# Rescheduling of start-up and tail work across Pool, Scalar, Vector and Tensor queues in the fused cross-attention and expert-attention kernel

A Trainium2 kernel in raw Bass, reviewed for correctness before it was run.

## The reference

~~~python
import numpy as np
import jax
import jax.numpy as jnp
def _softmax(x, axis=-1):
    return jax.nn.softmax(x, axis=axis)
def _gelu(x):
    return jax.nn.gelu(x, approximate=True)
def _silu(x):
    return jax.nn.silu(x)
def _sigmoid(x):
    return jax.nn.sigmoid(x)
def _layernorm(x, axis=-1, eps=1e-05):
    m = jnp.mean(x, axis=axis, keepdims=True)
    v = jnp.var(x, axis=axis, keepdims=True)
    return (x - m) / jnp.sqrt(v + eps)
def _scatter_add(tgt, idx, src, axis=0):
    return tgt.at[idx].add(src)
def _segment_sum(src, seg, n):
    return jax.ops.segment_sum(src, seg, n)
kernel_name = 'mk_flamingo_gated_d1_seqx_r2_9a1a53'
def setup_inputs(seed: int=0):
    np.random.seed(seed)
    _w = jnp.asarray
    def _rec_inputs():
        import jax
        import jax.numpy as jnp
        _rk = jax.random.key(seed)
        x = 7.22e-05 + 1 * jax.random.normal(jax.random.fold_in(_rk, 1), (8, 512, 512), jnp.float32)
        _lenS = 512 - jax.random.randint(jax.random.fold_in(_rk, 7), (8,), 0, max(1, 512 // 4) + 1, jnp.int32)
        _lenS2 = 512 - jax.random.randint(jax.random.fold_in(_rk, 8), (8,), 0, max(1, 512 // 4) + 1, jnp.int32)
        _ctx_1024P = jax.random.normal(jax.random.fold_in(_rk, 11), (8, 16, 512), jnp.float32)
        _ctx_1024c = jax.random.dirichlet(jax.random.fold_in(_rk, 511), 0.3 * jnp.ones((16,), jnp.float32), (8, 512))
        _ctx_1024t = jnp.einsum('bsk,bkd->bsd', _ctx_1024c, _ctx_1024P)
        _ctx_1024t = _ctx_1024t * jax.lax.rsqrt(jnp.mean(jnp.square(_ctx_1024t)) + 1e-12) * 0.953939
        ctx_1024 = -0.000514642 + 1.00011 * (_ctx_1024t + 0.3 * jax.random.normal(jax.random.fold_in(_rk, 611), (8, 512, 512), jnp.float32))
        _g = jax.random.normal(jax.random.fold_in(_rk, 9001), (2, 1), jnp.float32)
        _g = jnp.sign(_g) * jnp.maximum(jnp.abs(_g), 1.0) + (_g == 0) * 1.0
        g_xattn = _g[0]
        g_ffn = _g[1]
        return (x, ctx_1024, g_xattn, g_ffn)
    x, ctx_1024, g_xattn, g_ffn = _rec_inputs()
    def _L0_xattn_setup():
        import jax, jax.numpy as jnp
        import numpy as np
        B, L_ENC, L_DEC, D = (16, 256, 128, 512)
        key = jax.random.key(seed)
        k1, k2, k3, k4, k5, k6 = jax.random.split(key, 6)
        encoder_hc = jax.random.normal(k1, (B, L_ENC, D), dtype=jnp.float32)
        decoder_hq = jax.random.normal(k2, (B, L_DEC, D), dtype=jnp.float32)
        w_sim = jax.random.normal(k3, (3 * D,), dtype=jnp.float32) * 0.02
        b_sim = jax.random.normal(k4, (1,), dtype=jnp.float32) * 0.02
        W_qv = jax.random.normal(k5, (4 * D, D), dtype=jnp.float32) * 0.02
        b_qv = jax.random.normal(k6, (D,), dtype=jnp.float32) * 0.02
        return {'encoder_hc': encoder_hc, 'decoder_hq': decoder_hq, 'w_sim': w_sim, 'b_sim': b_sim, 'W_qv': W_qv, 'b_qv': b_qv}
    _L0_xattn_all = _L0_xattn_setup()
    _L0_xattn_in = {k: v for k, v in _L0_xattn_all.items() if k in ('w_sim', 'b_sim', 'W_qv', 'b_qv')}
    del _L0_xattn_all
    def _L0_ffn_setup():
        import jax, jax.numpy as jnp
        import numpy as np
        B, T, D = (4, 1024, 512)
        H, DH, E, SEL = (8, 64, 5, 2)
        def _topk_mask(logits, k):
            _, idx = jax.lax.top_k(logits, k)
            return jnp.sum(jax.nn.one_hot(idx, logits.shape[-1], dtype=logits.dtype), axis=-2)
        key = jax.random.key(seed)
        ks = jax.random.split(key, 7)
        s = 0.02
        x = jax.random.normal(ks[0], (B, T, D), dtype=jnp.float32)
        Wq = jax.random.normal(ks[1], (D, H * DH), dtype=jnp.float32) * s
        Wk = jax.random.normal(ks[2], (D, H * DH), dtype=jnp.float32) * s
        Ws = jax.random.normal(ks[3], (D, H * E), dtype=jnp.float32) * s
        Wd = jax.random.normal(ks[4], (D, H * E), dtype=jnp.float32) * s
        Wv = jax.random.normal(ks[5], (E, D, DH), dtype=jnp.float32) * s
        Wo = jax.random.normal(ks[6], (E, DH, D), dtype=jnp.float32) * s
        return {'x': x, 'Wq': Wq, 'Wk': Wk, 'Ws': Ws, 'Wd': Wd, 'Wv': Wv, 'Wo': Wo}
    _L0_ffn_all = _L0_ffn_setup()
    _L0_ffn_in = {k: v for k, v in _L0_ffn_all.items() if k in ('Wq', 'Wk', 'Ws', 'Wd', 'Wv', 'Wo')}
    del _L0_ffn_all
    return {'x': x, 'ctx_1024': ctx_1024, 'g_xattn': g_xattn, 'g_ffn': g_ffn, 'L0_xattn_w_sim': _L0_xattn_in['w_sim'], 'L0_xattn_b_sim': _L0_xattn_in['b_sim'], 'L0_xattn_W_qv': _L0_xattn_in['W_qv'], 'L0_xattn_b_qv': _L0_xattn_in['b_qv'], 'L0_ffn_Wq': _L0_ffn_in['Wq'], 'L0_ffn_Wk': _L0_ffn_in['Wk'], 'L0_ffn_Ws': _L0_ffn_in['Ws'], 'L0_ffn_Wd': _L0_ffn_in['Wd'], 'L0_ffn_Wv': _L0_ffn_in['Wv'], 'L0_ffn_Wo': _L0_ffn_in['Wo']}
def reference(x, ctx_1024, g_xattn, g_ffn, L0_xattn_w_sim, L0_xattn_b_sim, L0_xattn_W_qv, L0_xattn_b_qv, L0_ffn_Wq, L0_ffn_Wk, L0_ffn_Ws, L0_ffn_Wd, L0_ffn_Wv, L0_ffn_Wo):
    import jax
    import jax.numpy as jnp
    def _L0_xattn_ref(encoder_hc, decoder_hq, w_sim, b_sim, W_qv, b_qv):
        import jax, jax.numpy as jnp
        import numpy as np
        B, L_ENC, L_DEC, D = (16, 256, 128, 512)
        d = encoder_hc.shape[-1]
        w1, w2, w3 = (w_sim[:d], w_sim[d:2 * d], w_sim[2 * d:])
        Sim = (encoder_hc @ w1)[:, :, None] + (decoder_hq @ w2)[:, None, :] + jnp.einsum('bid,bjd->bij', encoder_hc * w3, decoder_hq) + b_sim[0]
        A = jax.nn.softmax(Sim, axis=2)
        hq_hat = jnp.einsum('bij,bjd->bid', A, decoder_hq)
        Batt = jax.nn.softmax(jnp.max(Sim, axis=2), axis=1)
        hc_bar = jnp.einsum('bi,bid->bd', Batt, encoder_hc)[:, None, :]
        hc_hat = jnp.broadcast_to(hc_bar, encoder_hc.shape)
        feats = jnp.concatenate([encoder_hc, hq_hat, encoder_hc * hq_hat, encoder_hc * hc_hat], axis=-1)
        hcq = feats @ W_qv + b_qv
        return hcq
    def _L0_ffn_ref(x, Wq, Wk, Ws, Wd, Wv, Wo):
        import jax, jax.numpy as jnp
        import numpy as np
        B, T, D = (4, 1024, 512)
        H, DH, E, SEL = (8, 64, 5, 2)
        def _topk_mask(logits, k):
            _, idx = jax.lax.top_k(logits, k)
            return jnp.sum(jax.nn.one_hot(idx, logits.shape[-1], dtype=logits.dtype), axis=-2)
        e, d, dh = Wv.shape
        h = Wq.shape[1] // dh
        b, t, _ = x.shape
        scale = dh ** (-0.5)
        q = (x @ Wq).reshape(b, t, h, dh).transpose(0, 2, 1, 3)
        k = (x @ Wk).reshape(b, t, h, dh).transpose(0, 2, 1, 3)
        gl_v = (x @ Ws).reshape(b, t, h, e)
        wv = _topk_mask(gl_v, SEL) * jax.nn.sigmoid(gl_v)
        xv = jnp.einsum('btd,edk->btek', x, Wv)
        v = jnp.einsum('bthe,btek->bhtk', wv, xv)
        scores = jnp.einsum('bhid,bhjd->bhij', q * scale, k)
        probs = jax.nn.softmax(scores, axis=-1)
        attn = jnp.einsum('bhij,bhjd->bihd', probs, v)
        gl_o = (x @ Wd).reshape(b, t, h, e)
        mask_o = _topk_mask(gl_o, SEL)
        out = jnp.einsum('bthe,bthk,ekd->btd', mask_o, attn, Wo)
        return out
    x = x + jnp.tanh(g_xattn[0]) * _L0_xattn_ref(_layernorm(x, axis=-1), ctx_1024, L0_xattn_w_sim, L0_xattn_b_sim, L0_xattn_W_qv, L0_xattn_b_qv)
    x = x + jnp.tanh(g_ffn[0]) * _L0_ffn_ref(_layernorm(x, axis=-1), L0_ffn_Wq, L0_ffn_Wk, L0_ffn_Ws, L0_ffn_Wd, L0_ffn_Wv, L0_ffn_Wo)
    return x
_drawn_inputs = setup_inputs
def setup_inputs(seed=0):
    import zlib
    import numpy as np
    out = dict(_drawn_inputs(seed))
    spreads = {}
    factors = {'L0_xattn_b_qv': 3.763,
     'L0_ffn_Wq': 8.0,
     'L0_ffn_Wk': 8.0,
     'L0_ffn_Ws': 5.314,
     'L0_ffn_Wd': 2.969}
    for name, (base, spread) in spreads.items():
        noise = np.random.default_rng([zlib.crc32(name.encode()), seed]).standard_normal(out[name].shape)
        drawn = base * np.exp(spread * noise) if base else spread * noise
        out[name] = jnp.asarray(drawn.astype(out[name].dtype))
    for name, factor in factors.items():
        out[name] = (out[name] * factor).astype(out[name].dtype)
    return out
~~~

## The kernel before

This version passed the check below.

Parts that the change does not touch are left out, as marked.

~~~python
from contextlib import ExitStack
from dataclasses import dataclass
import concourse.bass as bass
from concourse import mybir
F32 = mybir.dt.float32
F32R = mybir.dt.float32r
I32 = mybir.dt.int32
BF16 = mybir.dt.bfloat16
ALU = mybir.AluOpType
ACT = mybir.ActivationFunctionType
AX_X = mybir.AxisListType.X
P = 128
EPS = 1e-5
PASSES = ((0, 0), (0, 1), (1, 0))
def mean_rstd(dve, part, stats, size, mean, work, rstd, done, count):
    both, diff, var, guess = work[:, 0:2], work[:, 2], work[:, 3], work[:, 4]
    def written(n):
        dve.wait_ge(done, count + n)
    if part == 0:
        by_kind = stats.rearrange("p t k -> p k t")
        dve.tensor_tensor(both, by_kind[:, 1:3], by_kind[:, 4:6], ALU.add).then_inc(done, 1)
        dve.tensor_tensor(diff, by_kind[:, 1], by_kind[:, 4], ALU.subtract).then_inc(done, 1)
# ... lines 23 to 45 left out
ROOT_PARTS = 14
ROOT_STEPS = 17
# ... lines 48 to 77 left out
def cross_attention(nc, block, both, x, ctx, ctx_t, g_xattn, w_sim, w_sim_cols, b_sim, w_qv, b_qv, x1, w_vsd, wq, wk):
    B, T, D = x.shape
    NT, ND = T // P, D // P
    assert NT == ND == 4
    with ExitStack() as mem:
        def sb(name, shape, dt=F32):
            return mem.enter_context(nc.sbuf_tensor(name, shape, dt))
        def sem(name):
            return mem.enter_context(nc.semaphore(name))
# ... lines 87 to 124 left out
        ps_f = mem.enter_context(nc.psum_tensor("ps_f", [P, 2, D], F32))
        ps_s = mem.enter_context(nc.psum_tensor("ps_s", [P, 2, T], F32))
        ps_h = mem.enter_context(nc.psum_tensor("ps_h", [P, 2, T], F32))
        ps_t = mem.enter_context(nc.psum_tensor("ps_t", [P, 4, P], F32))
        ps_b = mem.enter_context(nc.psum_tensor("ps_b", [P, T], F32))
# ... lines 130 to 219 left out
        def _(sp):
            def load_x(b, second=False):
                for t in range(NT):
                    if second:
# ... lines 224 to 227 left out
            def load_ctx_t(b):
                for k in range(ND):
                    sp.wait_ge(et_ps, b * NT + k + 1)
                    sp.wait_ge(ew1_ready, b * NT + k + 1)
                    sp.dma_start(stage[:, k, :], of(ct_dram, b)[:, k, :]).then_inc(slot_loaded[k], 16)
            def load_ctx(b):
# ... lines 234 to 247 left out
            def store(b, t):
                sp.wait_ge(x1_ready, b * NT + t + 1)
                sp.dma_start(of(x1_dram, b)[:, t, :], x_sb[:, t, :]).then_inc(x1_stored, 16)
            def next_loads(b, more):
                load_ctx_t(b + 1)
                load_ctx(b + 1)
# ... lines 254 to 286 left out
            sp.dma_start(stage[:], of(x1_dram, 0)).then_inc(ahead_loaded, 16)
            sp.wait_ge(wec_ready, B * ND)
            sp.dma_start(we_raw[:, :, 0:w_vsd.shape[1]], w_vsd.rearrange("(k p) n -> p k n", p=P)).then_inc(both.wx_loaded, 16)
            sp.dma_start(wc_raw[:], wq.rearrange("(k p) n -> p k n", p=P)).then_inc(both.wq_loaded, 16)
            sp.wait_ge(wec_lo, B * ND)
            sp.dma_start(tmp[:], wk.rearrange("(k p) n -> p k n", p=P)).then_inc(both.wk_loaded, 16)
            for t in range(NT):
                store(B - 1, t)
        @block.gpsimd
        def _(pool):
# ... lines 297 to 308 left out
            def row_lo(b, k):
                pool.wait_ge(et_hi, b * ND + k + 1)
                take_lo(pool, e_t2, k, e_t).then_inc(et_lo, 1)
            def rows_lo(b):
                for k in range(ND):
                    row_lo(b, k)
            def first_row_lo(t, copies):
                cols = slice(t * P, (t + 1) * P)
                pool.wait_ge(et_hi, copies)
                pool.tensor_tensor(e_t2[:, 1, :, cols], e_t[:, :, cols], e_t2[:, 0, :, cols].bitcast(F32),
                                   ALU.subtract).then_inc(et_lo, 1)
            def scaled_lo(b, k):
                pool.wait_ge(eh_hi, b * ND + k + 1)
                take_lo(pool, eh_t2, k, tmp).then_inc(eh_lo, 1)
            def rest(b):
                for k in range(ND):
# ... lines 325 to 328 left out
                if t == 0:
                    pool.wait_ge(bias_ready, 1)
                    pool.wait_ge(res_loaded, b * 16 + 16)
                pool.tensor_tensor(x_sb[:, t, :], x_sb[:, t, :], bias_row[:], ALU.add).then_inc(xb_ready, 1)
            pool.wait_ge(es_lo, NT - 1)
            ctx_lo(0, True, (0, 1))
            pool.wait_ge(es_lo, NT)
            ctx_lo(0, True, (2, 3))
            weight_lo(wh, wh_raw, 0, (0, 1, 2))
            pool.wait_ge(newton, 2 * ROOT_STEPS)
            weight_lo(wh, wh_raw, 0, (3,))
            weight_lo(weh, weh_raw, ND, range(ND))
            scaled_lo(0, 0)
            scaled_lo(0, 1)
            scaled_lo(0, 2)
            first_row_lo(0, 3)
            scaled_lo(0, 3)
            first_row_lo(3, 4)
            pool.wait_ge(wec_ready, ND)
            add_bias(0, 0)
            add_bias(0, 1)
            add_bias(0, 2)
            ctx_lo(1)
            add_bias(0, NT - 1)
            rows_lo(1)
            with pool.Fori(0, B - 2) as b:
                rest(b + 1)
                ctx_lo(b + 2)
                add_bias(b + 1, NT - 1)
                rows_lo(b + 2)
            rest(B - 1)
            add_bias(B - 1, NT - 1)
            for k in range(ND):
                pool.wait_ge(both.wq_hi, k + 1)
                take_lo(pool, c_t2, k, wc_raw).then_inc(both.wq_lo, 1)
        turned_e = [ps_t[:]] + [bank.rearrange("p (k t) -> p k t", k=ND) for bank in (ps_s[:, 0, :], ps_s[:, 1, :], ps_b[:])]
        turned_a = [ps_t[:], ps_h[:, 1, :].rearrange("p (k t) -> p k t", k=ND)]
        first_turned = [ps_t[:]] + [bank.rearrange("p (k t) -> p k t", k=ND)
                                    for bank in (ps_f[:, 0, :], ps_f[:, 1, :], ps_h[:, 0, :])]
        turned_y = [ps_h[:, 0, :], ps_s[:, 0, :], ps_s[:, 1, :], ps_t[:].rearrange("p k t -> p (k t)")]
        @block.scalar
        def _(act):
            def copy_e(b, t, first=False):
                act.wait_ge(et_ps, b * NT + t + 1)
                act.activation(e_t[:, :, t * P:(t + 1) * P], first_turned[t] if first else turned_e[t],
                               ACT.Copy).then_inc(et_copied, 1)
            def first_scaled(t):
# ... lines 376 to 382 left out
            def first_scaled_hi(t):
                cols = slice(t * P, (t + 1) * P)
                act.wait_ge(es_ready, t + 1)
                act.activation(es_t2[:, 0, :, cols], tmp[:, :, cols], ACT.Copy).then_inc(es_hi, 1)
            def ctx_t_hi(b, k, first):
                cast_hi(act, c_t2, k, ctx_t_source(act, b, k, first)).then_inc(ct_hi, 1)
            def scaled_e_hi(b, k):
                act.wait_ge(es_ready, b * ND + k + 1)
                act.activation(es_t2[:, 0, k, :], tmp[:, k, :], ACT.Copy).then_inc(es_hi, 1)
            def ctx_hi(b, first, tiles=range(NT)):
                for t in tiles:
# ... lines 394 to 398 left out
            def rows_hi(b, tiles):
                for k in tiles:
                    act.activation(e_t2[:, 0, k, :], e_t[:, k, :], ACT.Copy).then_inc(et_hi, 1)
            def first_row_hi(t):
                cols = slice(t * P, (t + 1) * P)
                act.activation(e_t2[:, 0, :, cols], e_t[:, :, cols], ACT.Copy).then_inc(et_hi, 1)
            def softmax_exp(b, t):
                act.wait_ge(nmax_ready, b * NT + t + 1)
# ... lines 407 to 410 left out
            def probs_hi(b, t):
                act.wait_ge(at_ps, b * NT + t + 1)
                act.activation(a_t2[:, 0, :, t * P:(t + 1) * P], turned_a[t % 2], ACT.Copy).then_inc(at_hi, 1)
            def normalise(b, t):
                act.wait_ge(rden_ready, b * NT + t + 1)
                act.activation(a_sb[:, t % 2, :], a_sb[:, t % 2, :], ACT.Copy, scale=rden[:, t:t + 1]).then_inc(a_ready, 1)
# ... lines 417 to 426 left out
            def weighted_row(b):
                act.wait_ge(shares_ready, b * ND + ND)
                act.wait_ge(rtot_ready, b + 1)
                act.activation(hc[:], shares[:], ACT.Copy, scale=rtot[:, 0:1]).then_inc(hc_ready, 1)
            def attended(b, first, more):
                if not first:
                    row_weights(b)
                    act.wait_ge(feat_ps, b * NT)
                    rows_hi(b, range(ND))
                for k in range(ND):
                    act.wait_ge(ht_ps, b * ND + k + 1)
                    act.activation(h_t2[:, 0, k, :], ps_h[:, k % 2, :], ACT.Copy).then_inc(ht_hi, 1)
                    if first and k == 1:
                        row_weights(b)
                    act.wait_ge(eh_ready, b * ND + k + 1)
                    act.activation(eh_t2[:, 0, k, :], tmp[:, k, :], ACT.Copy).then_inc(eh_hi, 1)
                    if not first and k == 0:
                        weighted_row(b)
# ... lines 445 to 452 left out
                for k in range(ND):
                    act.wait_ge(wec_ready, b * ND + k + 1)
                    act.activation(wec[:, 0, k, :], tmp[:, k, :], ACT.Copy).then_inc(wec_hi, 1)
                    if more and k in (1, 2):
                        if k == 1:
# ... lines 458 to 467 left out
            def first_softmax():
# ... lines 469 to 477 left out
                ctx_hi(0, True, (0, 1))
                softmax_exp(0, 0)
                copy_e(0, 1, True)
                first_scaled(2)
                first_scaled_hi(2)
                first_scaled_hi(3)
                normalise(0, 0)
                softmax_exp(0, 1)
                copy_e(0, 2, True)
                normalise(0, 1)
                copy_e(0, 3, True)
                ctx_hi(0, True, (2,))
                probs_hi(0, 0)
                softmax_exp(0, 2)
                ctx_hi(0, True, (3,))
                normalise(0, 2)
                weights_hi(wh, wh_raw, wh_loaded, (0, 1))
                softmax_exp(0, 3)
                probs_hi(0, 1)
                normalise(0, 3)
                probs_hi(0, 2)
                probs_hi(0, 3)
                weights_hi(wh, wh_raw, wh_loaded, (2, 3))
                first_row_hi(1)
                first_row_hi(2)
                weights_hi(weh, weh_raw, weh_loaded, range(ND))
            first_softmax()
            attended(0, True, True)
            with act.Fori(0, B - 2) as b:
                front(b + 1)
                softmax(b + 1)
                attended(b + 1, False, True)
            front(B - 1)
            softmax(B - 1)
            attended(B - 1, False, False)
            act.wait_ge(ahead_loaded, 16)
            act.wait_ge(x1_newton, ROOT_STEPS + 1)
            for t in range(NT):
# ... lines 516 to 530 left out
        def _(dve):
# ... lines 532 to 548 left out
            def first_normalise(t):
                dve.wait_ge(newton if t >= 2 else first_newton, ROOT_STEPS)
                dve.tensor_scalar(e_sb[:, t, :], e_sb[:, t, :], mean[:, t:t + 1], rstd[:, t:t + 1],
                                  ALU.subtract, ALU.mult).then_inc(e_ready, 1)
            def normalise_x(b, t):
                if t == 0:
                    dve.wait_ge(newton, b * ROOT_STEPS + ROOT_STEPS)
                dve.tensor_scalar(e_sb[:, t, :], e_sb[:, t, :], mean[:, t:t + 1], rstd[:, t:t + 1],
                                  ALU.subtract, ALU.mult).then_inc(e_ready, 1)
            def row_dot(b, t):
                dve.wait_ge(e_ready, b * NT + t + 1)
                if t >= 2:
                    dve.wait_ge(ew1_ready, b * NT + t - 1)
                dve.tensor_tensor_reduce(out=junk[:, t % 2, :], in0=e_sb[:, t, :], in1=w1_row[:], scale=1.0,
                                         scalar=0.0, op0=ALU.mult, op1=ALU.add,
                                         accum_out=ew1[:, t:t + 1]).then_inc(ew1_ready, 1)
            def ctx_t_lo(b, k, first):
                dve.wait_ge(ct_hi, b * ND + k + 1)
                take_lo(dve, c_t2, k, x_sb if first else stage).then_inc(ct_lo, 1)
            def scaled_e(b, k):
                dve.wait_ge(wec_lo, b * ND - ND + k + 1)
                dve.tensor_scalar(tmp[:, k, :], e_t[:, k, :], w3_col[:, k:k + 1], w2_col[:, k:k + 1],
                                  ALU.mult, ALU.add).then_inc(es_ready, 1)
            def scaled_e_lo(b, k):
                dve.wait_ge(es_hi, b * ND + k + 1)
                take_lo(dve, es_t2, k, tmp).then_inc(es_lo, 1)
            def first_scaled(t):
                dve.wait_ge(et_ps, t + 1)
# ... lines 577 to 582 left out
            def first_scaled_lo(t):
                cols = slice(t * P, (t + 1) * P)
                dve.wait_ge(es_ready, t + 1)
                dve.wait_ge(es_hi, t + 1)
                dve.tensor_tensor(es_t2[:, 1, :, cols], tmp[:, :, cols], es_t2[:, 0, :, cols].bitcast(F32),
                                  ALU.subtract).then_inc(es_lo, 1)
            def first_row_lo(t, copies):
                cols = slice(t * P, (t + 1) * P)
                dve.wait_ge(et_hi, copies)
                dve.tensor_tensor(e_t2[:, 1, :, cols], first_turned[t], e_t2[:, 0, :, cols].bitcast(F32),
                                  ALU.subtract).then_inc(et_lo, 1)
            def row_dots(b):
                for t in range(NT):
                    row_dot(b, t)
                bias_dots(b)
            def first_dots():
                dve.wait_ge(ew1_ready, NT)
                dve.wait_ge(dots_loaded, 2 * 16)
                dve.tensor_scalar(ew1[:], ps_b[:, 0:NT], bsim_col[:, 0:1], None, ALU.add).then_inc(ew1_biased, 1)
            def bias_dots(b):
                dve.wait_ge(ew1_ready, b * NT + NT)
                dve.tensor_scalar(ew1[:], ew1[:], bsim_col[:, 0:1], None, ALU.add).then_inc(ew1_biased, 1)
            def front(b):
                row_dots(b)
                dve.wait_ge(et_copied, b * NT + NT)
                scaled_e(b, 0)
                for k in range(ND):
                    if k + 1 < ND:
                        scaled_e(b, k + 1)
                    if k == 0:
                        residual(b - 1, 0)
                    ctx_t_lo(b, k, False)
                    scaled_e_lo(b, k)
                residual(b - 1, 1)
                x1_row_stats(b - 1, 0)
                x1_row_stats(b - 1, 1)
            def row_max(b, t):
                dve.wait_ge(s_ready, b * NT + t + 1)
                dve.tensor_reduce(nmax[:, t:t + 1], ps_s[:, t % 2, :], AX_X, ALU.max, negate=True).then_inc(
                    nmax_ready, 1)
            def invert(b, t):
                dve.wait_ge(a_exp, b * NT + t + 1)
                dve.reciprocal(rden[:, t:t + 1], den[:, t:t + 1]).then_inc(rden_ready, 1)
            def normalise(b, t):
                invert(b, t)
                dve.wait_ge(rden_ready, b * NT + t + 1)
                dve.tensor_scalar(a_sb[:, t % 2, :], a_sb[:, t % 2, :], rden[:, t:t + 1], None,
                                  ALU.mult).then_inc(a_ready, 1)
            def probs_lo(b, t):
                dve.wait_ge(at_hi, b * NT + t + 1)
                dve.tensor_tensor(a_t2[:, 1, :, t * P:(t + 1) * P], turned_a[t % 2],
                                  a_t2[:, 0, :, t * P:(t + 1) * P].bitcast(F32), ALU.subtract).then_inc(at_lo, 1)
            def row_totals(b):
                dve.wait_ge(nmax_ready, b * NT + NT)
                dve.wait_ge(ew1_biased, b + 1)
                dve.scalar_tensor_tensor(mtot[:], nmax[:], -1.0, ew1[:], ALU.mult, ALU.add).then_inc(totals_ready, 1)
            def first_softmax():
# ... lines 640 to 681 left out
                for part in range(ROOT_PARTS):
                    root(1, part)
            def softmax(b, more):
                def next_root(parts):
                    if more:
# ... lines 687 to 698 left out
                probs_lo(b, 1)
                residual(b - 1, 2)
                row_max(b, 3)
                x1_row_stats(b - 1, 2)
                next_root(range(7))
                normalise(b, 3)
                row_totals(b)
                next_root(range(7, ROOT_PARTS))
                probs_lo(b, 2)
                probs_lo(b, 3)
            def row_share(b, k):
                dve.tensor_tensor_reduce(out=junk[:, k % 2, :], in0=e_t[:, k, :], in1=ps_b[:], scale=1.0, scalar=0.0,
                                         op0=ALU.mult, op1=ALU.add, accum_out=shares[:, k:k + 1]).then_inc(shares_ready, 1)
            def row_shares(b, tiles):
                for k in tiles:
                    if k == 0:
                        dve.wait_ge(bexp_ready, b + 1)
                        dve.reciprocal(rtot[:], btot[:]).then_inc(rtot_ready, 1)
                    if k >= 2:
                        dve.wait_ge(shares_ready, b * ND + k - 1)
                    row_share(b, k)
            def row_weights_max(b):
                dve.wait_ge(totals_turned, b + 1)
                dve.tensor_reduce(ngmax[:], ps_b[:], AX_X, ALU.max, negate=True).then_inc(ngmax_ready, 1)
            def attended(b, first, more):
                if not first:
                    row_weights_max(b)
                    row_shares(b, (0,))
                    residual(b - 1, NT - 1)
                    x1_row_stats(b - 1, NT - 1)
                    row_shares(b, range(1, ND - 1))
                for k in range(ND):
                    if first and k == 1:
                        row_weights_max(b)
                    dve.wait_ge(ht_hi, b * ND + k + 1)
                    dve.tensor_tensor(h_t2[:, 1, k, :], ps_h[:, k % 2, :], h_t2[:, 0, k, :].bitcast(F32),
                                      ALU.subtract).then_inc(ht_lo, 1)
                    dve.tensor_tensor(tmp[:, k, :], ps_h[:, k % 2, :], e_t[:, k, :], ALU.mult).then_inc(eh_ready, 1)
                    if not first and k == 0:
                        row_shares(b, (ND - 1,))
                    if first and k < 2:
                        first_row_lo(1 + k, 1 + k)
                    if more and k < ND - 1:
                        normalise_x(b + 1, k)
                if first:
                    row_shares(b, range(ND))
                if more:
                    normalise_x(b + 1, ND - 1)
                dve.wait_ge(wraw_loaded, 2 * 16)
                for k in range(ND + 1):
                    if k < ND:
                        dve.wait_ge(hc_ready, b + 1)
                        dve.wait_ge(eh_lo, b * ND + k + 1)
                        dve.scalar_tensor_tensor(tmp[:, k, :], wc_raw[:, k, :], hc[:, k:k + 1], we_raw[:, k, :],
                                                 ALU.mult, ALU.add).then_inc(wec_ready, 1)
                    if k:
                        dve.wait_ge(wec_hi, b * ND + k)
                        take_lo(dve, wec, k - 1, tmp).then_inc(wec_lo, 1)
                if not first:
                    keep_stats(b - 1)
                    dve.wait_ge(all_stats_done, b)
            def residual(b, t):
                dve.wait_ge(xb_ready, b * NT + t + 1)
                dve.wait_ge(feat_ps, b * NT + t + 1)
                dve.scalar_tensor_tensor(x_sb[:, t, :], ps_f[:, t % 2, :], gate[:, 0:1], x_sb[:, t, :],
                                         ALU.mult, ALU.add).then_inc(x1_ready, 1)
# ... lines 765 to 786 left out
            for t in range(NT):
                residual(B - 1, t)
                x1_row_stats(B - 1, t)
                if t == 1:
                    for k in range(ND):
                        dve.wait_ge(both.wx_hi, k + 1)
                        dve.tensor_tensor(c_2[:, 1, k, 0:w_vsd.shape[1]], we_raw[:, k, 0:w_vsd.shape[1]],
                                          c_2[:, 0, k, 0:w_vsd.shape[1]].bitcast(F32), ALU.subtract).then_inc(both.wx_lo, 1)
                    for t_next in range(NT):
                        cols = slice(t_next * P, (t_next + 1) * P)
                        dve.wait_ge(both.yt_hi, t_next + 1)
                        dve.tensor_tensor(es_t2[:, 1, :, cols], turned_y[t_next].rearrange("p (k t) -> p k t", k=ND),
                                          es_t2[:, 0, :, cols].bitcast(F32), ALU.subtract).then_inc(both.yt_lo, 1)
        @block.tensor
        def _(pe):
            pe.wait_ge(ident_ready, 2)
            def product(out, left, right, start, stop, ready=None):
# ... lines 804 to 811 left out
                return last
            def fill(times):
                for _ in range(times):
                    pe.transpose(ps_b[:, P:2 * P], ident[:], ident[:])
            def turn_e(b, t, first=False):
# ... lines 817 to 822 left out
                last.then_inc(et_ps, 1)
            def first_dots(t):
                pe.wait_ge(et_copied, t + 1)
                for k in range(ND):
                    last = pe.matmul(ps_b[:, t:t + 1], e_t[:, k, t * P:(t + 1) * P], w1_col[:, k:k + 1], start=k == 0,
                                     stop=k == ND - 1)
                last.then_inc(ew1_ready, 1)
            def scores(b, t, first=False):
                def ready(k):
# ... lines 832 to 856 left out
            def attend(b, k):
# ... lines 858 to 860 left out
                if k >= 2:
                    pe.wait_ge(eh_ready, b * ND + k - 1)
                product(ps_h[:, k % 2, :], lambda l, j: c_2[:, l, j, k * P:(k + 1) * P],
                        lambda r, j: a_t2[:, r, j, :], True, True).then_inc(ht_ps, 1)
# ... lines 865 to 869 left out
            def feats(b, t, part):
                out = ps_f[:, t % 2, :]
                cols = slice(t * P, (t + 1) * P)
                if part == 0:
# ... lines 874 to 876 left out
                    product(out, lambda l, k: h_t2[:, l, k, cols], lambda r, k: wh[:, r, k, :], True, False,
                            lambda k: pe.wait_ge(ht_lo, b * ND + k + 1))
                elif part == 1:
                    pe.wait_ge(w_lo, 2 * ND)
                    product(out, lambda l, k: eh_t2[:, l, k, cols], lambda r, k: weh[:, r, k, :], False, False,
                            lambda k: pe.wait_ge(eh_lo, b * ND + k + 1))
                else:
                    pe.wait_ge(wec_lo, b * ND + ND)
                    pe.wait_ge(et_lo, b * ND + ND)
                    product(out, lambda l, k: e_t2[:, l, k, cols], lambda r, k: wec[:, r, k, :], False,
                            True).then_inc(feat_ps, 1)
            def turn_y(t):
                pe.wait_ge(both.y_act, t + 1)
                if t == 0:
                    pe.wait_ge(eh_ready, B * ND)
                for k in range(ND):
                    last = pe.transpose(turned_y[t][:, k * P:(k + 1) * P], stage[:, t, k * P:(k + 1) * P], ident[:])
                last.then_inc(both.yt_ps, 1)
            LAST_FEATS = [(2, 2), (3, 0), (3, 1), (3, 2)]
            def first_feats(b, more, first=False):
                for k in range(ND):
                    attend(b, k)
# ... lines 899 to 910 left out
            def softmax(b, first):
                scores(b, 0, first)
                if not first:
                    scores(b, 1, False)
                    feats(b - 1, *LAST_FEATS[0])
                    scores(b, 2, False)
                    turn_a(b, 0, False)
                    turn_a(b, 1, False)
                    scores(b, 3, False)
                    feats(b - 1, *LAST_FEATS[1])
                    feats(b - 1, *LAST_FEATS[2])
                    turn_a(b, 2, False)
                    turn_a(b, 3, False)
                    turn_totals(b)
                    feats(b - 1, *LAST_FEATS[3])
                    return
                scores(b, 1, True)
                first_dots(0)
                fill(4)
                scores(b, 2, True)
                turn_a(b, 0, True)
                scores(b, 3, True)
                turn_a(b, 1, True)
                turn_a(b, 2, True)
                fill(3)
                first_dots(1)
                fill(3)
                first_dots(2)
                fill(3)
                turn_a(b, 3, True)
                fill(3)
                first_dots(NT - 1)
            pe.wait_ge(stats_done, 1)
            fill(18)
            turn_e(0, 0, True)
            turn_e(0, 1, True)
            fill(8)
            softmax(0, True)
            first_feats(0, True, True)
            softmax(1, False)
            with pe.Fori(1, B - 1) as b:
                first_feats(b, True)
                softmax(b + 1, False)
            first_feats(B - 1, False)
            for t, part in LAST_FEATS:
                feats(B - 1, t, part)
def expert_attention(nc, block, both, x1, g_ffn, wk, wo, out):
    B, T, D = x1.shape
    NT, ND = T // P, D // P
    H, DH = 8, 64
    NV = wo.shape[0]
    E = NV // DH
    NL = H * E
    NX = NV + 2 * NL
    PAIRS = H // 2
    KZ = -(-NV // P)
    SCALE = float(DH) ** -0.5
    assert NT == ND == 4 and 2 * DH == P and H * DH == D
    LAST = KZ - 1
    HALF = NV - LAST * P
    assert 2 * HALF == P
    STEPS = H * NT
    BANKS = 4
    PAIR = 2 * NT
    ROUNDS = STEPS // BANKS
    SCORES, BEFORE, TURNS, BEHIND, AFTER = range(5)
    PLACES = range(5)
    def head_tile(n):
        return n // PAIR * 2 + n % 2, n % PAIR // 2
    AT = {}
# ... lines 981 to 992 left out
    OUT_AT = (4, 6, 8, 10)
    COEFFICIENTS_AT = (3, 5, 7, 8)
    PRODUCTS_AT = (5, 7, 9, 10)
    LAST_SUMS_AT = (10, 11)
    NORMALISE_AT = -3
    COPY_LAST_AT = 11
    CUT = 5
    assert ROUNDS - CUT == 3
    HALVES = [(half, slice(half * NT // 2, half * NT // 2 + NT // 2)) for half in range(2)]
    assert all(CUT - ROUNDS <= n < CUT + ROUNDS for n, place in AT.values())
    FIRST_AT = {**AT, ("experts", 2): (-1, BEHIND), ("q", 2): (1, BEHIND), ("k", 2): (2, BEFORE),
# ... lines 1004 to 1006 left out
    RING = 3
    ORDER = [what for n in range(CUT, CUT + ROUNDS) for place in PLACES
             for what in units_at(n, place) + units_at(n - ROUNDS, place) if what[0] != "values"]
    AHEAD = [what for what in ORDER if AT[what][0] < CUT]
    assert len(ORDER) % RING == 0
    FIRST_IN = {("q", 0): ("experts", 2), ("k", 0): ("experts", 0), ("experts", 2): ("experts", 1)}
    FIRST_BEHIND = {("q", 0): None, ("k", 0): ("experts", 0), ("experts", 2): ("experts", 1), ("experts", 3): ("k", 0),
# ... lines 1014 to 1016 left out
    with ExitStack() as mem:
        def sb(name, shape, dt=F32):
            return mem.enter_context(nc.sbuf_tensor(name, shape, dt))
        def sem(name):
            return mem.enter_context(nc.semaphore(name + "_2"))
# ... lines 1022 to 1053 left out
        ps_s = mem.enter_context(nc.psum_tensor("ps_s_2", [P, BANKS, T], F32))
        ps_o = mem.enter_context(nc.psum_tensor("ps_o_2", [P, T], F32))
        ps_r = mem.enter_context(nc.psum_tensor("ps_r_2", [P, RING, D], F32))
# ... lines 1057 to 1117 left out
        WEIGHT_TILES = [(name, k) for name in ("wk", "wo") for k in range(KZ if name == "wo" else ND)]
# ... lines 1119 to 1128 left out
        WO_HI_AT = CUT - ROUNDS + 1
        WO_LO_AT = WO_HI_AT + 1
# ... lines 1131 to 1133 left out
        def take_weight_lo(eng, name, k):
            eng.wait_ge(w_hi[name], k + 1)
            eng.tensor_tensor(weight_tile(name, 1, k), passing(name, 1, k),
                              weights[name][own_rows(name, 1, k), 0, k, :].bitcast(F32),
                              ALU.subtract).then_inc(w_lo[name], 1)
        def head_rows(a):
            return slice(a * DH, a * DH + DH)
        COMPARISONS, GATES = 2 * (E - 1), 5
        V_STEPS = 2 * E - 1
        POOL_SUMS, LAST_PAIR = H - 3, PAIRS - 1
        @block.sync
        def _(sp):
# ... lines 1146 to 1149 left out
            def store(b):
                for t in range(NT):
                    sp.wait_ge(out_ready, NT + b * NT + t + 1)
                    sp.dma_start(of(out_dram, b)[:, t, :], x_res[:, t, :]).then_inc(out_stored, 16)
            def steady(b, more):
                if more:
                    sp.wait_ge(yt_ps, b * NT + 2 * NT)
# ... lines 1157 to 1238 left out
        def _(act):
            def take_weights(name):
                for k in range(weights[name].shape[2]):
# ... lines 1242 to 1245 left out
                    act.activation(weight_tile(name, 0, k), passing(name, 0, k), ACT.Copy).then_inc(w_hi[name], 1)
            def normalise(b, tiles):
                act.wait_ge(norm_ready, b)
                act.wait_ge(x1_loaded, b * 16)
# ... lines 1250 to 1384 left out
        def _(dve):
# ... lines 1386 to 1432 left out
            def part_lo(b, name, n, first):
                ps = ps_r[:, bank_of((name, n), first), :]
                if name == "turn_y":
                    cols = slice(n * P, (n + 1) * P)
                    dve.wait_ge(yt_hi, b * NT + n + 1)
                    dve.tensor_tensor(y_t2[:, 1, :, cols], ps.rearrange("p (k t) -> p k t", k=ND),
                                      y_t2[:, 0, :, cols].bitcast(F32), ALU.subtract).then_inc(yt_lo, 1)
                elif name == "q":
                    dve.wait_ge(q_hi, b * PAIRS + n + 1)
                    dve.scalar_tensor_tensor(q2[:, n % 2, 1, :], ps, SCALE, q2[:, n % 2, 0, :].bitcast(F32), ALU.mult,
                                             ALU.subtract).then_inc(q_lo, 1)
                elif name == "k":
                    dve.wait_ge(k_hi, b * PAIRS + n + 1)
                    dve.tensor_tensor(k2[:, n % 2, 1, :], ps, k2[:, n % 2, 0, :].bitcast(F32),
                                      ALU.subtract).then_inc(k_lo, 1)
                elif name == "turn_z":
                    dve.wait_ge(zt_hi, b * KZ + n + 1)
                    rows, high = (slice(HALF, P), 1) if n == LAST else (slice(0, P), 0)
                    dve.tensor_tensor(z_t2[rows, 1, n, :], ps[rows], z_t2[rows, high, n, :].bitcast(F32),
                                      ALU.subtract).then_inc(zt_lo, 1)
                elif name == "result":
                    if n == 0:
# ... lines 1455 to 1529 left out
            def last_mix(h, pair_turned):
# ... lines 1531 to 1537 left out
                dve.tensor_tensor(last_product(h), pair_turned[:, :, a, :].unsqueeze(2).broadcast_to(shape),
                                  coef[:, h].unsqueeze(3).broadcast_to(shape), ALU.mult).then_inc(z_dve, 1)
            def last_mix_half(half, tiles, a):
                h = H - 2 + a
                if a == 0:
# ... lines 1543 to 1557 left out
            def turned_z_lo(half, k):
# ... lines 1559 to 1561 left out
                dve.tensor_tensor(z_t2[rows, 1, k, cols], ps_s[rows, 1 + k, half_cols(0)],
                                  z_t2[rows, high, k, cols].bitcast(F32), ALU.subtract).then_inc(zt_lo, 1)
            def last_result(b, t):
                if t == 0:
# ... lines 1566 to 1569 left out
            def last_rounds(b):
                tiles = range((CUT + 1) * BANKS, STEPS)
                (first, first_tiles), (second, second_tiles) = HALVES
                everything = slice(0, NT)
                last_add(1, everything, 2, 0)
                row_sums(b, 2)
                for n in tiles[:BANKS]:
                    row_max(b, n)
                coefficients(b, 2)
                for h in (2, 3):
                    last_mix(h, turned_pair(1))
                last_add(2, everything, 3, 1)
                for n in tiles[BANKS:]:
                    row_max(b, n)
                last_mix(4, turned_pair(2))
                row_sums(b, 3)
                coefficients(b, 3)
                last_mix(5, turned_pair(2))
                for a in range(2):
                    last_mix_half(first, first_tiles, a)
                dve.wait_ge(z_pool, b * POOL_SUMS + 2)
                last_add(5, first_tiles, 6, 2)
                last_add(6, first_tiles, 7, 3)
                last_add(7, first_tiles, 8, 4)
                for a in range(2):
                    last_mix_half(second, second_tiles, a)
                for k in range(KZ):
                    turned_z_lo(first, k)
                dve.wait_ge(z_pool, b * POOL_SUMS + 3)
                last_add(6, second_tiles, 9, 5)
                last_add(7, second_tiles, 10, 6)
                last_result(b, 0)
                for k in range(KZ):
                    turned_z_lo(second, k)
                for t in range(1, NT):
                    last_result(b, t)
            dve.wait_ge(both.feat_ps, B * NT)
            dve.memset(norm[:], 0.0).then_inc(out_ready, NT)
            dve.wait_ge(both.x1_stats_done, B * NT)
            for part in range(ROOT_PARTS + 1):
                last_norm(part)
            for n in range(CUT - ROUNDS, CUT):
                for place in PLACES:
                    step(0, n, place, True)
                if n == WO_LO_AT:
                    for k in range(KZ):
                        take_weight_lo(dve, "wo", k)
# ... lines 1617 to 1842 left out
def program(nc, x, ctx, ctx_t, g_xattn, g_ffn, w_sim, w_sim_cols, b_sim, w_qv, b_qv, wq, wk, w_vsd, wo, x1, out):
    B, T, D = x.shape
    NT, ND = T // P, D // P
    with ExitStack() as mem:
        def sb(name, shape, dt=F32):
            return mem.enter_context(nc.sbuf_tensor(name, shape, dt))
        def sem(name):
            return mem.enter_context(nc.semaphore(name))
# ... lines 1851 to 1865 left out
def kernel(x, ctx_1024, g_xattn, g_ffn, L0_xattn_w_sim, L0_xattn_b_sim, L0_xattn_W_qv, L0_xattn_b_qv,
# ... lines 1867 to 1872 left out
    D = x.shape[2]
# ... lines 1874 to 1892 left out
    for name, a in arrays.items():
        a = np.ascontiguousarray(a)
        feed[f"in_{name}"] = a
        args[name] = nc.dram_tensor(f"in_{name}", a.shape, mybir.dt.from_np(a.dtype), kind="ExternalInput").ap()
    out = nc.dram_tensor("out_dram", x.shape, F32, kind="ExternalOutput").ap()
    x1 = nc.dram_tensor("x1_dram", x.shape, F32, kind="Internal").ap()
# ... lines 1899 to 1902 left out
~~~

## The change

The change reorders existing work to shorten the first batch and the tail, leaving the arithmetic as it was. Pool's bias adds for batch 0 are held back so that they stay clear of Vector work. The first batch's softmax, attention halves and row weights are issued closer to the critical path, and the Tensor queue's first row dots move ahead of some of the warm-up transposes. In the last round of the expert attention, one of the two second-half mixes is moved behind the first half's turned low parts, so the Tensor engine can start on the result sooner.

~~~diff
--- before.py
+++ after.py
@@ -343,10 +343,11 @@
             scaled_lo(0, 2)
             first_row_lo(0, 3)
             scaled_lo(0, 3)
             first_row_lo(3, 4)
-            pool.wait_ge(wec_ready, ND)
+            pool.wait_ge(wec_lo, ND)
             add_bias(0, 0)
+            pool.wait_ge(ew1_ready, 2 * NT)
             add_bias(0, 1)
             add_bias(0, 2)
             ctx_lo(1)
             add_bias(0, NT - 1)
@@ -492,10 +493,10 @@
                 ctx_hi(0, True, (3,))
                 normalise(0, 2)
                 weights_hi(wh, wh_raw, wh_loaded, (0, 1))
                 softmax_exp(0, 3)
+                normalise(0, 3)
                 probs_hi(0, 1)
-                normalise(0, 3)
                 probs_hi(0, 2)
                 probs_hi(0, 3)
                 weights_hi(wh, wh_raw, wh_loaded, (2, 3))
                 first_row_hi(1)
@@ -605,13 +606,12 @@
             def front(b):
                 row_dots(b)
                 dve.wait_ge(et_copied, b * NT + NT)
                 scaled_e(b, 0)
+                residual(b - 1, 0)
                 for k in range(ND):
                     if k + 1 < ND:
                         scaled_e(b, k + 1)
-                    if k == 0:
-                        residual(b - 1, 0)
                     ctx_t_lo(b, k, False)
                     scaled_e_lo(b, k)
                 residual(b - 1, 1)
                 x1_row_stats(b - 1, 0)
@@ -719,32 +719,39 @@
                     row_share(b, k)
             def row_weights_max(b):
                 dve.wait_ge(totals_turned, b + 1)
                 dve.tensor_reduce(ngmax[:], ps_b[:], AX_X, ALU.max, negate=True).then_inc(ngmax_ready, 1)
+            def attended_half(b, k):
+                dve.wait_ge(ht_hi, b * ND + k + 1)
+                dve.tensor_tensor(h_t2[:, 1, k, :], ps_h[:, k % 2, :], h_t2[:, 0, k, :].bitcast(F32),
+                                  ALU.subtract).then_inc(ht_lo, 1)
+                dve.tensor_tensor(tmp[:, k, :], ps_h[:, k % 2, :], e_t[:, k, :], ALU.mult).then_inc(eh_ready, 1)
             def attended(b, first, more):
-                if not first:
+                if first:
+                    attended_half(b, 0)
+                    row_weights_max(b)
+                    first_row_lo(1, 1)
+                    attended_half(b, 1)
+                    first_row_lo(2, 2)
+                    normalise_x(b + 1, 0)
+                    attended_half(b, 2)
+                    normalise_x(b + 1, 1)
+                    attended_half(b, 3)
+                    row_shares(b, range(ND))
+                    normalise_x(b + 1, 2)
+                    normalise_x(b + 1, 3)
+                else:
                     row_weights_max(b)
                     row_shares(b, (0,))
                     residual(b - 1, NT - 1)
                     x1_row_stats(b - 1, NT - 1)
                     row_shares(b, range(1, ND - 1))
-                for k in range(ND):
-                    if first and k == 1:
-                        row_weights_max(b)
-                    dve.wait_ge(ht_hi, b * ND + k + 1)
-                    dve.tensor_tensor(h_t2[:, 1, k, :], ps_h[:, k % 2, :], h_t2[:, 0, k, :].bitcast(F32),
-                                      ALU.subtract).then_inc(ht_lo, 1)
-                    dve.tensor_tensor(tmp[:, k, :], ps_h[:, k % 2, :], e_t[:, k, :], ALU.mult).then_inc(eh_ready, 1)
-                    if not first and k == 0:
-                        row_shares(b, (ND - 1,))
-                    if first and k < 2:
-                        first_row_lo(1 + k, 1 + k)
-                    if more and k < ND - 1:
-                        normalise_x(b + 1, k)
-                if first:
-                    row_shares(b, range(ND))
-                if more:
-                    normalise_x(b + 1, ND - 1)
+                    for k in range(ND):
+                        attended_half(b, k)
+                        if k == 0:
+                            row_shares(b, (ND - 1,))
+                        if more:
+                            normalise_x(b + 1, k)
                 dve.wait_ge(wraw_loaded, 2 * 16)
                 for k in range(ND + 1):
                     if k < ND:
                         dve.wait_ge(hc_ready, b + 1)
@@ -931,16 +938,15 @@
                 turn_a(b, 0, True)
                 scores(b, 3, True)
                 turn_a(b, 1, True)
                 turn_a(b, 2, True)
-                fill(3)
                 first_dots(1)
-                fill(3)
+                fill(2)
                 first_dots(2)
                 fill(3)
                 turn_a(b, 3, True)
+                first_dots(NT - 1)
                 fill(3)
-                first_dots(NT - 1)
             pe.wait_ge(stats_done, 1)
             fill(18)
             turn_e(0, 0, True)
             turn_e(0, 1, True)
@@ -1590,12 +1596,12 @@
                 dve.wait_ge(z_pool, b * POOL_SUMS + 2)
                 last_add(5, first_tiles, 6, 2)
                 last_add(6, first_tiles, 7, 3)
                 last_add(7, first_tiles, 8, 4)
-                for a in range(2):
-                    last_mix_half(second, second_tiles, a)
+                last_mix_half(second, second_tiles, 0)
                 for k in range(KZ):
                     turned_z_lo(first, k)
+                last_mix_half(second, second_tiles, 1)
                 dve.wait_ge(z_pool, b * POOL_SUMS + 3)
                 last_add(6, second_tiles, 9, 5)
                 last_add(7, second_tiles, 10, 6)
                 last_result(b, 0)
~~~

## The check

The check is the build for the chip, then a run in the instruction-level simulator with its race detector on. The run must end, and the outputs must be finite and agree with the reference within bounds. The ways it can end:

A. it passes
B. a data race: two accesses to the same memory (SBUF, PSUM or DRAM) that nothing orders, a PSUM bank conflict among them
C. a semaphore race: a wait that different increments can meet, or an increment or clear that is not ordered with a wait and can change what the wait sees
D. deadlock or hang: instructions wait on each other for ever, whether the build finds the cycle, the simulator stops, or the run times out
E. NaN or inf turns up in an output or on the way
F. wrong values: finite, but they differ from the reference by more than the check allows
G. a read of memory that was never written or still holds another tile's data, or an access out of bounds
H. the build refuses the kernel: no space, an operand or instruction that the hardware rules do not allow, or a check of the builder such as low-precision accumulation
I. the chip stops the program with an error

## The review, before the run

**ps_b in the first softmax (least trusted).** `ps_b` is `[P, T]` fp32, 512 words per partition, exactly one PSUM bank.
- PE `first_dots(t)` writes `ps_b[:, t:t + 1]`. `fill` runs `pe.transpose(ps_b[:, P:2 * P], ident[:], ident[:])`, so it writes columns 128–255 of the same bank on all four quadrants.
- The Vector reader is `dve.tensor_scalar(ew1[:], ps_b[:, 0:NT], ...)`, released by `dve.wait_ge(ew1_ready, NT)` (and `dots_loaded`). The fourth `ew1_ready` increment comes from the last matmul of `first_dots(NT - 1)`.
- Before, the tail was `turn_a(3)`, `fill(3)`, `first_dots(NT - 1)`. Every fill preceded that increment in PE order, and PE's next `ps_b` write, `turn_totals`, should depend on the biased `ew1` through `totals_ready`.
- Now the tail is `first_dots(NT - 1)`, `fill(3)`. Three transposes follow the releasing increment. `fill` has no wait, and nothing PE signals after it can precede Vector's read: the next signal is `ht_ps` from `attend`, used only in `attended(0)`.
- So Vector's read of columns 0–3 and PE's writes of columns 128–255 are unordered in one bank and the same quadrants. The columns are disjoint, so values survive. The Trainium skill's PSUM page still counts a TensorE write against a VectorE read of one bank and quadrant as a collision, whatever the columns. A checker comparing only bytes would miss it.

**Pool gates.** `wec_lo >= ND` implies `wec_hi` and `wec_ready`, so it is stronger than the old wait. `ew1_ready` gets 4 increments from PE for batch 0 and 4 from `row_dots(1)`, so `2 * NT` is reachable. `residual(0, 0)` needs only `add_bias(0, 0)`, issued before the new gate. `row_dots(1)` needs no later bias add. No cycle in the visible code.

**Vector `attended`, first batch.** `row_weights_max` still follows half 0 and precedes half 1. ACT raises `ht_hi` 2 before `row_weights`, so half 1 can proceed. `first_row_lo(1, 1)` still precedes `eh_ready` 2, which `attend(3)` waits for before PE reaches `ps_f[:, 0]`. `first_row_lo(2, 2)` still precedes half 3, covered by `ht_lo` 4. `e_ready` order stays 0,1,2,3. `junk` reuse keeps its `shares_ready` and `hc_ready` chain. For later batches the emitted order is identical.

**Vector `front`.** `residual(b - 1, 0)` moves ahead of one `scaled_e`. Its `xb_ready` and `feat_ps` belong to the previous batch and do not depend on that `scaled_e`. Safe.

**ACT `normalise(0, 3)` before `probs_hi(0, 1)`.** It waits for `rden_ready` 4, produced by `invert(0, 3)` after `a_exp` 4. `a_sb` slot 1 is still written after `softmax_exp(0, 3)`, and `a_ready` order holds. If the omitted Vector `first_softmax` places `probs_lo(0, 1)` before `invert(0, 3)`, ACT and Vector would wait on each other. The visible lines do not settle this.

**Tail of expert attention.** `z_dve` mix order is unchanged, so the 9 and 10 passed to the second-half `last_add` calls still match. Two things remain open. If PE's first `turn_z` needs the last mix, `turned_z_lo(first, k)` now waits in a cycle. If PE reuses the second pair's bank on the strength of `zt_lo` alone, the later mix is no longer covered.

**Layouts and numerics.** No shape, dtype, index or accumulation flag changes. The fills fall outside any open `first_dots` group, so `has_written` clearing is harmless. No new uninitialised read is visible.

Chances: A 24%, B 57%, C 2%, D 13%, E 0.5%, F 2%, G 0.5%, H 0.5%, I 0.5%.

Forecast: B

## The result

The version failed with a data race.

~~~text
PsumBankConflict: PSUM bank conflict (core 0): DVE READ(ps_b) and the earlier PE WRITE(ps_b) both use PSUM bank 7, partitions 0-31, and nothing orders them: the earlier instruction is PE instruction #134 and engine DVE is only synchronized with PE instructions through #131. Two engines may not access one 2048-byte PSUM bank within the same 32-partition quadrant at the same time, reads included and whether or not their bytes overlap (here partitions 0-127 on PE and 0-127 on DVE): the bank is one single-ported RAM per partition and the hardware does not arbitrate. On trn2 the NEFF runs to completion and NRT reports TRAINIUM_NC_ERROR_TYPE_PSUM_COLLISION (NRT_EXEC_COMPLETED_WITH_ERR, code 1004), a colliding read can return corrupted data and a colliding Activation or DVE write is mostly dropped; measured for every pairing of a PE write, an Activation read or write and a DVE read or write in one block, clean across quadrants and across banks. Order the two with a semaphore wait, or put them on different banks. (neuron-cc's scheduler fences such pairs, in a pass concourse does not run; Tile serializes the accesses to each PSUM bank.)
Prior Instruction I-1630 :  PE Matmult out=[dt.float32@ps_b_set+128:[[512, 128], [1, 128]]] in=[dt.float32@ident_set:[[128, 128], [1, 128]], dt.float32@ident_set:[[128, 128], [1, 128]]] start_tensor_calc=True stop_tensor_calc=True is_transpose=True tile_size=(128, 128) tile_position=(0, 0) 
Current Instruction I-909 : DVE TensorScalarPtr wait:S[dots_loaded]>=32 out=[dt.float32@ew1_set:[[4, 128], [1, 4]]] in=[dt.float32@ps_b_set:[[512, 128], [1, 4]], dt.float32@bsim_col_set:[[1, 128], [1, 1]]] op0=AluOpType.add reverse0=False op1=AluOpType.bypass reverse1=False apply_transpose=False is_tensor_scalar_addr=False is_scalar_tensor_tensor=False is_tensor_tensor_scan=False negate_second_output=False  update:S[ew1_biased]++1
~~~

## The repair

A later version passed the same check. Against the failing version:

~~~diff
--- before.py
+++ after.py
@@ -938,20 +938,20 @@
                 turn_a(b, 0, True)
                 scores(b, 3, True)
                 turn_a(b, 1, True)
                 turn_a(b, 2, True)
                 first_dots(1)
                 fill(2)
                 first_dots(2)
                 fill(3)
                 turn_a(b, 3, True)
+                fill(2)
                 first_dots(NT - 1)
-                fill(3)
             pe.wait_ge(stats_done, 1)
             fill(18)
             turn_e(0, 0, True)
             turn_e(0, 1, True)
             fill(8)
             softmax(0, True)
             first_feats(0, True, True)
             softmax(1, False)
             with pe.Fori(1, B - 1) as b:
~~~

## Why

**The fault.** The change swapped two lines at the end of the Tensor queue's first softmax. Before it, the queue ran `turn_a(b, 3, True)`, `fill(3)`, `first_dots(NT - 1)`. After it, the queue ran `turn_a(b, 3, True)`, `first_dots(NT - 1)`, `fill(3)`.

`fill` is warm-up work whose output goes to a live bank: `pe.transpose(ps_b[:, P:2 * P], ident[:], ident[:])`. `first_dots(t)` puts its result in `ps_b[:, t:t + 1]`. A row of `ps_b` holds 512 fp32 values, which is 2048 bytes and one whole PSUM bank, so columns 0–3 and columns 128–255 share a bank. Both sides touch all 128 partitions.

**Order of events.**
1. The last matmul of `first_dots(NT - 1)` carries `last.then_inc(ew1_ready, 1)` and brings the semaphore to 4.
2. That is what the Vector engine waits for: `dve.wait_ge(ew1_ready, NT)`, then `dve.wait_ge(dots_loaded, 2 * 16)`. It then reads `ps_b[:, 0:NT]` in the `tensor_scalar` that adds `bsim_col`.
3. In Tensor program order, three transposes into the same bank now follow that matmul. They wait for nothing, and no signal that the Vector engine has seen covers them.

**The message by arithmetic.** The Vector engine is ordered with the Tensor queue "only … through #131", and the conflicting write is #134. The difference is three, the length of `fill(3)`. So #131 fits the matmul that raises `ew1_ready` to 4, and #132 to #134 fit the fills.

The prior instruction agrees. It writes `ps_b_set+128` with 128 columns, has `ident_set` as both inputs and `is_transpose=True`. The current instruction is the read of four columns of `ps_b_set` that updates `ew1_biased`.

**The repair.** It deletes the `fill(3)` after `first_dots(NT - 1)` and puts `fill(2)` before it. Every fill of this phase now precedes the increment in Tensor program order, and matmuls complete in that order. The wait on `ew1_ready` therefore covers the fills as well.

This cures the fault, because the read gains a real ordering against each fill. Moving the trailing `fill(3)` ahead of the releasing increment, or removing it, is what matters. The new count of two has no visible bearing on correctness, and putting `fill(3)` back in its old place should serve as well (not run).

**What has nothing to do with it.** The repair touches only these lines, and the later version passed. The rest of the change stands in it unaltered:
- the Pool gates on `wec_lo` and `ew1_ready`;
- the Scalar swap of `normalise(0, 3)` and `probs_hi(0, 1)`;
- the Vector reorderings in `front` and `attended`;
- the `fill(3)` dropped ahead of `first_dots(1)`, and the `fill(3)` between `first_dots(1)` and `first_dots(2)` shortened to `fill(2)`;
- the split of `last_mix_half` in the tail.

The shortened fills between `first_dots(1)` and `first_dots(2)` do no harm because they come before the increment that releases the read.

**Not settled.** The body of `turn_totals`, which the review expected to be the next Tensor write to `ps_b`, is left out. So is the place of the read among the other steps of the Vector engine's `first_softmax`. The passing run shows that no further unordered pair was reported. It does not show how close in time the read and the fills come.

## On a chip

It can do harm: the Trainium skill's PSUM page measures a TensorE write against a VectorE read in one bank and quadrant as a hardware collision even at disjoint columns, with status 1004 and possibly wrong read data. Corrupted values in `ew1` would enter the row totals. Whether the three transposes really overlap the read in time was not shown.

## The review in hindsight

The review was right in letter and in cause. The deciding step was to ask which Tensor instructions follow the one that releases the reader: "Three transposes follow the releasing increment. `fill` has no wait". It then refused to let disjoint columns settle the matter, and worked from the bank's size and the quadrants touched. The message's #131 and #134 match its count of three.

It left two places open, both as possible deadlocks and the second also as an uncovered reuse of a bank: the Scalar swap of `normalise(0, 3)` and `probs_hi(0, 1)`, and the tail of the expert attention. Both depend on lines that are left out, and the later version, which keeps both edits, passed. One phrase in the main argument goes too far: "The columns are disjoint, so values survive" holds for the bytes stored in the bank, but a colliding read can return corrupted data, as the message says.

## What to carry to other kernels

When warm-up or filler matmuls are moved, treat their output as a real PSUM write: find its bank and list which other engines read or write that bank around it. A semaphore raised by a matmul covers that matmul and those before it in the Tensor queue, never the ones after it. Disjoint columns do not separate two engines in one bank and quadrant, so place filler before the releasing increment or send it to another bank, and in either place check what else accesses that bank with nothing to order it.
